# A change to a kernel

A Trainium2 kernel in Tile. Each change is traced through the code before it is run; then its result is given, and at the end why.

## The reference

~~~python
import numpy as np
import jax
import jax.numpy as jnp
def _softmax(x, axis=-1):
    return jax.nn.softmax(x, axis=axis)
def _gelu(x):
    return jax.nn.gelu(x, approximate=True)
def _silu(x):
    return jax.nn.silu(x)
def _sigmoid(x):
    return jax.nn.sigmoid(x)
def _layernorm(x, axis=-1, eps=1e-05):
    m = jnp.mean(x, axis=axis, keepdims=True)
    v = jnp.var(x, axis=axis, keepdims=True)
    return (x - m) / jnp.sqrt(v + eps)
def _scatter_add(tgt, idx, src, axis=0):
    return tgt.at[idx].add(src)
def _segment_sum(src, seg, n):
    return jax.ops.segment_sum(src, seg, n)
kernel_name = 'mk_prb_d1_jaxref_r2_e63069'
def setup_inputs(seed: int=0):
    np.random.seed(seed)
    _w = jnp.asarray
    def _L0_attn_setup():
        import jax, jax.numpy as jnp
        import numpy as np
        B, N, DM, H = (1, 1024, 512, 16)
        CURV = 1.0
        key = jax.random.key(seed)
        ks = jax.random.split(key, 5)
        s = 1.0 / np.sqrt(DM)
        x = jax.random.normal(ks[0], (B, N, DM), dtype=jnp.float32)
        Wq = jax.random.uniform(ks[1], (DM, DM), jnp.float32, -s, s)
        Wk = jax.random.uniform(ks[2], (DM, DM), jnp.float32, -s, s)
        Wv = jax.random.uniform(ks[3], (DM, DM), jnp.float32, -s, s)
        Wo = jax.random.uniform(ks[4], (DM, DM), jnp.float32, -s, s)
        return {'x': x, 'Wq': Wq, 'Wk': Wk, 'Wv': Wv, 'Wo': Wo}
    _L0_attn_in = _L0_attn_setup()
    def _L0_ffn_setup():
        import jax, jax.numpy as jnp
        import numpy as np
        INT4_QMAX = 7.0
        def simulate_quantize_int4(w):
            scale = jnp.max(jnp.abs(w)) / INT4_QMAX
            q = jnp.clip(jnp.round(w / scale), -8.0, 7.0)
            return q * scale
        key = jax.random.key(seed)
        k_x, k_w, k_bias, k_a, k_b = jax.random.split(key, 5)
        d_in, features, rank = (512, 512, 16)
        x = jax.random.normal(k_x, (4, 4096, d_in), dtype=jnp.float32)
        kernel = jax.random.normal(k_w, (d_in, features), dtype=jnp.float32)
        bias = jax.random.normal(k_bias, (features,), dtype=jnp.float32)
        a = jax.random.normal(k_a, (d_in, rank), dtype=jnp.float32) * (1.0 / np.sqrt(d_in))
        b = jax.random.normal(k_b, (rank, features), dtype=jnp.float32) * 0.01
        return {'x': x, 'kernel': kernel, 'bias': bias, 'a': a, 'b': b}
    _L0_ffn_in = _L0_ffn_setup()
    _d = {'L0_attn_x': _L0_attn_in['x'], 'L0_attn_Wq': _L0_attn_in['Wq'], 'L0_attn_Wk': _L0_attn_in['Wk'], 'L0_attn_Wv': _L0_attn_in['Wv'], 'L0_attn_Wo': _L0_attn_in['Wo'], 'L0_ffn_kernel': _L0_ffn_in['kernel'], 'L0_ffn_bias': _L0_ffn_in['bias'], 'L0_ffn_a': _L0_ffn_in['a'], 'L0_ffn_b': _L0_ffn_in['b']}
    _x0 = _d['L0_attn_x']
    _d['L0_attn_x'] = jax.random.normal(jax.random.fold_in(jax.random.key(seed), 1), (8, 1024, 512), dtype=_x0.dtype)
    del _x0
    return _d
def reference(L0_attn_x, L0_attn_Wq, L0_attn_Wk, L0_attn_Wv, L0_attn_Wo, L0_ffn_kernel, L0_ffn_bias, L0_ffn_a, L0_ffn_b):
    def _L0_attn_ref(x, Wq, Wk, Wv, Wo):
        import jax, jax.numpy as jnp
        import numpy as np
        B, N, DM, H = (1, 1024, 512, 16)
        CURV = 1.0
        b, n, d = x.shape
        hd = d // H
        def split_heads(t):
            return t.reshape(b, n, H, hd).transpose(0, 2, 1, 3)
        q = split_heads(x @ Wq.T)
        k = split_heads(x @ Wk.T)
        v = split_heads(x @ Wv.T)
        q_norm_sq = jnp.sum(q * q, axis=-1, keepdims=True)
        k_norm_sq = jnp.sum(k * k, axis=-1)[:, :, None, :]
        qk = jnp.einsum('bhnd,bhmd->bhnm', q, k)
        diff_sq = jnp.maximum(q_norm_sq + k_norm_sq - 2.0 * qk, 0.0)
        denom = jnp.maximum((1.0 - CURV * q_norm_sq) * (1.0 - CURV * k_norm_sq), 1e-06)
        cosh_arg = jnp.maximum(1.0 + 2.0 * CURV * diff_sq / denom, 1.0)
        distance = jnp.where(cosh_arg > 1.0, jnp.arccosh(jnp.maximum(cosh_arg, 1.0 + 1e-12)), 0.0)
        attn = jax.nn.softmax(-distance, axis=-1)
        out = jnp.einsum('bhnm,bhmd->bhnd', attn, v)
        out = out.transpose(0, 2, 1, 3).reshape(b, n, d)
        return out @ Wo.T
    def _L0_ffn_ref(x, kernel, bias, a, b):
        import jax, jax.numpy as jnp
        import numpy as np
        INT4_QMAX = 7.0
        def simulate_quantize_int4(w):
            scale = jnp.max(jnp.abs(w)) / INT4_QMAX
            q = jnp.clip(jnp.round(w / scale), -8.0, 7.0)
            return q * scale
        w = simulate_quantize_int4(kernel)
        y = jnp.einsum('bsd,df->bsf', x, w) + bias
        lora = jnp.einsum('bsr,rf->bsf', jnp.einsum('bsd,dr->bsr', x, a), b)
        return y + lora
    x = L0_attn_x
    xn = _layernorm(x, axis=-1)
    x = x + _L0_attn_ref(xn, L0_attn_Wq, L0_attn_Wk, L0_attn_Wv, L0_attn_Wo) + _L0_ffn_ref(xn, L0_ffn_kernel, L0_ffn_bias, L0_ffn_a, L0_ffn_b)
    return x
_drawn_inputs = setup_inputs
def setup_inputs(seed=0):
    import zlib
    import numpy as np
    out = dict(_drawn_inputs(seed))
    spreads = {}
    factors = {'L0_attn_Wq': 8.0,
     'L0_attn_Wk': 8.0,
     'L0_attn_Wv': 8.0,
     'L0_attn_Wo': 8.0,
     'L0_ffn_a': 8.0,
     'L0_ffn_b': 8.0}
    for name, (base, spread) in spreads.items():
        noise = np.random.default_rng([zlib.crc32(name.encode()), seed]).standard_normal(out[name].shape)
        drawn = base * np.exp(spread * noise) if base else spread * noise
        out[name] = jnp.asarray(drawn.astype(out[name].dtype))
    for name, factor in factors.items():
        out[name] = (out[name] * factor).astype(out[name].dtype)
    return out
~~~

## The kernel

This version passes the check below. Parts that the changes do not touch are left out, as marked.

~~~python
import concourse.bass as bass
import concourse.tile as tile
from collections import deque
from concourse import mybir
from concourse._compat import with_exitstack
from concourse.masks import make_identity
F32 = mybir.dt.float32
F32R = mybir.dt.float32r
AF = mybir.ActivationFunctionType
ALU = mybir.AluOpType
AX = mybir.AxisListType
P = 128
HD = 32
N = 1024
HALF = 512
KT = 8
D = 512
DC = 4
LN_EPS = 1e-5
ROUND = 12582912.0
# ... lines 21 to 26 stand in the diff
class Fast:
    def __init__(self, ctx, tc, x, WqT, WkT, WvT, WoT, Wf, bias, laT, lb, out, least):
        self.tc, self.nc = tc, tc.nc
        self.x, self.out, self.least = x, out, least
        self.W = dict(q=WqT, k=WkT, v=WvT, o=WoT, f=Wf)
        self.bias, self.laT, self.lb = bias, laT, lb
        self.B = x.shape[0] // N
        self.const = ctx.enter_context(tc.tile_pool(name="const", bufs=1))
        self.pool = ctx.enter_context(tc.tile_pool(name="work", bufs=1))
        self.dram = ctx.enter_context(tc.tile_pool(name="dram", bufs=2, space=bass.MemoryType.DRAM))
# ... lines 37 to 45 stand in the diff
    def m(self, shape):
        self.uid += 1
        tag = "m"
        if self.prologue:
            self.flip = (self.flip + 1) % 4
            if self.flip:
                return self.ps.tile([P, 2 * HALF], F32, tag="psc", name=f"mp_{self.uid}", bufs=3)[
# ... lines 53 to 61 stand in the diff
        make_identity(nc, self.ident)
# ... lines 63 to 69 stand in the diff
            c = self.const.tile([P, 1], F32, tag=name, name=name)
            nc.gpsimd.memset(c, value)
            return c
        self.b_zero = constant(0.0, "b_zero")
        self.b_one = constant(1.0, "b_one")
        self.b_m1 = constant(-1.0, "b_m1")
        self.b_eps = constant(LN_EPS, "b_eps")
        self.fg = self.const.tile([64, 4], F32, tag="fg", name="fg")
        for rows, values in ((slice(0, 32), (0.0, 2.0, 2.0, 0.0)), (slice(32, 64), (1.0, 0.0, 0.0, 1.0))):
            for i, v in enumerate(values):
                nc.gpsimd.memset(self.fg[rows, i : i + 1], v)
        self.norm_min = self.const.tile([64, P], F32, tag="norm_min", name="norm_min")
        nc.gpsimd.memset(self.norm_min, 3e38)
    def split_weight(self, which, scratch, layout):
        nc = self.nc
        w = self.t([P, DC, D], "opq", 2)
        hi = self.t([P, DC, D], "opk", 2)
        src = self.W[which].rearrange("(c p) o -> p c o", p=P)
        for c in range(DC):
            nc.scalar.dma_start(w[:, c, :], src[:, c, :])
        if which == "f":
            self.quantise(w)
        nc.scalar.activation(r_(hi), w, AF.Copy)
        nc.vector.tensor_tensor(r_(w), w, hi, ALU.subtract)
        for i, part in enumerate((hi, w)):
            layout(scratch, i, part)
    def quantise(self, wf):
# ... lines 97 to 103 left out
        row = self.m([1, P])
# ... lines 105 to 109 left out
        scale = self.t([P, 1], "q_scale")
# ... lines 111 to 120 left out
        for c in range(DC):
            ab = self.m([P, D])
            nc.tensor.matmul(ab, la[:, c * P : (c + 1) * P], lb, start=True, stop=True)
            nc.vector.scalar_tensor_tensor(wf[:, c, :], wf[:, c, :], scale, ab, ALU.mult, ALU.add)
    def weights_qk(self):
        nc, dram = self.nc, self.dram
        self.wqk_d = dram.tile([DC, P, 2, 2, DC, P], F32, tag="wqk_d", name="wqk_d", bufs=1)
        for i, which in enumerate("qk"):
            def layout(d, j, part, i=i):
                for g in range(DC):
                    nc.sync.dma_start(d[g, :, i, j, :, :], part[:, :, g * P : (g + 1) * P])
            self.split_weight(which, self.wqk_d, layout)
    def weights_v(self):
        nc, dram = self.nc, self.dram
        self.wv_d = dram.tile([2, P, 2, DC, 2 * P], F32, tag="wv_d", name="wv_d", bufs=1)
        def layout(d, j, part):
            for h in range(2):
                nc.sync.dma_start(d[h, :, j, :, :], part[:, :, h * 2 * P : (h + 1) * 2 * P])
        self.split_weight("v", self.wv_d, layout)
    def weights_big(self):
        nc, dram = self.nc, self.dram
        self.big_d = {}
        for which in "fo":
            self.big_d[which] = dram.tile([P, 2, DC, D], F32, tag=f"w{which}_d", name=f"w{which}_d", bufs=1)
            def layout(d, j, part):
# ... lines 146 to 164 stand in the diff
    def passes(self, po, lhs, rhs, last=True):
        nc = self.nc
        n = 0
        for c in range(DC):
            for i, j in ((0, 0), (0, 1), (1, 0)):
                nc.tensor.matmul(po, r_(lhs(i, c)), r_(rhs(j, c)), start=(n == 0), stop=(last and n == 11))
# ... lines 171 to 181 stand in the diff
        xts = [self.xin[b, t] for t in (2 * k, 2 * k + 1)]
        for j, xt in enumerate(xts):
            stats = self.t([P, nc.vector.BN_STATS_DIM], "stats", 2)
            nc.vector.bn_stats(stats, xt)
# ... lines 186 to 194 stand in the diff
        nc.vector.tensor_scalar(nt, nt, -0.5, 1.5, ALU.mult, ALU.add)
        nc.vector.tensor_tensor(rs, rs, nt, ALU.mult)
# ... lines 197 to 204 stand in the diff
            self.xnT = self.t([P, 2, DC, N], "xnT")
        xnT = self.xnT
        xt = self.xin.pop((b, t))
        ptr = self.m([P, DC * P])
        for c in range(DC):
            nc.tensor.transpose(ptr[:, c * P : (c + 1) * P], xt[:, c * P : (c + 1) * P], self.ident)
            yield 0.11
# ... lines 212 to 218 stand in the diff
        nc.scalar.copy(r_(hi), src)
# ... lines 220 to 330 stand in the diff
        nc = self.nc
# ... lines 332 to 347 stand in the diff
        for k in range(2):
            part = vs[:, k * P : (k + 1) * P]
# ... lines 350 to 359 stand in the diff
                nc.tensor.matmul(
                    pv[hf * 64 : (hf + 1) * 64, i : i + 1],
                    vs[:, i * 64 : (i + 1) * 64],
                    self.ones[:, 0:1],
                    start=True,
                    stop=True,
                )
                yield 0.16
        yield None
# ... lines 369 to 389 stand in the diff
        yield T_MM
        n = 0
        for c in range(DC):
            for i, j in ((0, 0), (0, 1), (1, 0)):
# ... lines 394 to 431 stand in the diff
        opq, opk = self.ops[pair]
        psc = self.ps.tile([P, N], F32, tag="psc", name=f"psc_{i}", bufs=3)
        for hf in range(2):
            cols = slice(hf * HALF, (hf + 1) * HALF)
            nc.tensor.matmul(
# ... lines 437 to 466 stand in the diff
        if kt == 0:
            self.pav[pair] = self.ps.tile([P, HALF], F32, tag="pav", name=f"pav_{pair}", bufs=1)
        pav = self.pav[pair]
        v = self.v[b, g // 2][g % 2]
        for hf in range(2):
            for hh in range(2):
                q = hf * 2 + hh
                c0 = pr * 64 + hh * HD
                nc.tensor.matmul(
                    pav[q * HD : (q + 1) * HD, :],
                    v[:, kt, c0 : c0 + HD],
                    self.w[pair * 16 + kt * 2 + hh][:, hf * HALF : (hf + 1) * HALF],
                    start=(kt == 0),
                    stop=(kt == KT - 1),
                )
    def den_item(self, pair, part):
        nc = self.nc
        pd = self.m([P, HALF])
        for k in range(2):
            for hf in range(2):
                for hh in range(2):
                    q = hf * 2 + hh
                    ws = self.ws[pair, part * 2 + k, hh]
                    nc.tensor.matmul(
                        pd[q * HD : (q + 1) * HD, :],
                        self.ones[:, 0:HD],
                        ws[:, hf * HALF : (hf + 1) * HALF],
                        start=(k == 0),
                        stop=(k == 1),
                    )
                    yield 0.235
        yield None
        ds = self.t([P, HALF], "ds", 2)
        nc.scalar.copy(ds, pd)
# ... lines 501 to 558 stand in the diff
            items.append((b0, due, cost, f, args))
        for b in range(B):
            s = b * S
# ... lines 562 to 596 stand in the diff
        def drain(gen):
            for c in gen:
                if c is None:
                    self.now += 1
# ... lines 601 to 654 stand in the diff
                if due <= i + 160:
# ... lines 656 to 666 stand in the diff
                    if it[3] == self.den_item:
                        urgent = None
                c = next(cur, "end")
# ... lines 670 to 682 stand in the diff
        nc.sync.dma_start(row, mn)
        one = self.t([1, 1], "mn1")
        nc.vector.tensor_reduce(one, row, AX.X, ALU.min)
        nc.vector.tensor_scalar(one, one, NORM_LEAST, None, ALU.is_ge)
        nc.sync.dma_start(self.least, one)
@with_exitstack
def fast_block(ctx, tc, *args):
    Fast(ctx, tc, *args).run()
def kernel(**inputs):
    import numpy as np
    import concourse.bacc as bacc
    from concourse.bass_utils import run_bass_kernel_spmd
    x = np.asarray(inputs["L0_attn_x"])
    B, N_, D_ = x.shape
    def transposed(name):
        return np.ascontiguousarray(np.asarray(inputs[name]).T)
    arrays = {
        "x": np.ascontiguousarray(x.reshape(B * N_, D_)),
# ... lines 701 to 705 left out
        "bias": np.ascontiguousarray(inputs["L0_ffn_bias"]).reshape(1, D_),
# ... lines 707 to 710 left out
    args = [
        nc.dram_tensor(f"in_{n}", a.shape, mybir.dt.from_np(a.dtype), kind="ExternalInput").ap()
        for n, a in arrays.items()
    ]
    args.append(nc.dram_tensor("out_0", (B * N_, D_), F32, kind="ExternalOutput").ap())
    args.append(nc.dram_tensor("least", (1, 1), F32).ap())
# ... lines 717 to 729 left out
~~~

## The check

Each version is built for the chip and then run in the instruction-level simulator with its race detector on. The run must end, and the outputs must be finite and agree with the reference within bounds. A version can fail by a data race, a semaphore race, a deadlock, NaN or inf, wrong values, a read of memory that it has not written, or a refusal by the build. The simulator fills memory that was never written with NaN and refuses most reads of bytes that still belong to an earlier tile. Tile gives a tile its slot at its first write; tiles of one tag take their slots in the order in which the code first writes them, while other ready work may be reordered; a deadlock over slots is found when the kernel is built.

## Change 1, to the kernel above

~~~diff
--- before.py
+++ after.py
@@ -21,6 +21,9 @@
 SQRT_SET = 3
 KR = 102
 NORM_LEAST = 16.0
+CAP = 2.4
+LAG = 6
+W = 11
 T_MM = 0.216
 def r_(ap):
     return ap.bitcast(F32R)
@@ -37,9 +40,10 @@
         self.ps = ctx.enter_context(tc.tile_pool(name="ps", bufs=1, space=bass.MemoryType.PSUM))
         self.uid = 0
         self.events = {}
-        self.now = -1000
+        self.now = -200
         self.prologue = True
         self.flip = 0
+        self.stalls = 0
     def t(self, shape, tag, bufs=1, pool=None):
         self.uid += 1
         return (pool or self.pool).tile(shape, F32, tag=tag, name=f"{tag}_{self.uid}", bufs=bufs)
@@ -53,9 +57,12 @@
                     : shape[0], : shape[1]
                 ]
         return self.ps.tile(shape, F32, tag=tag, name=f"m_{self.uid}", bufs=1)
+    def after(self, steps, f, *args):
+        self.events.setdefault(max(self.now + steps, self.now + 1), []).append((f, args))
     def at(self, step, f, *args):
-        assert step > self.now, (step, self.now)
-        self.events.setdefault(step, []).append((f, args))
+        self.after(step - self.now, f, *args)
+    def dma(self, steps, dst, src):
+        self.after(steps, lambda: self.nc.sync.dma_start(dst, src))
     def setup(self):
         nc = self.nc
         self.ident = self.const.tile([P, P], F32, tag="ident", name="ident")
@@ -63,7 +70,7 @@
         self.head_sum = self.const.tile([P, HD], F32, tag="head_sum", name="head_sum")
         nc.gpsimd.memset(self.head_sum, 0.0)
         for h in range(4):
-            nc.gpsimd.memset(self.head_sum[h * HD : (h + 1) * HD, h : h + 1], 1.0)
+            nc.gpsimd.memset(self.head_sum[h * HD : (h + 1) * HD, 8 * h : 8 * h + 1], 1.0)
         self.ones = self.const.tile([P, P], F32, tag="ones", name="ones")
         nc.gpsimd.memset(self.ones, 1.0)
         def constant(value, name):
@@ -146,19 +153,21 @@
                 nc.sync.dma_start(d[:, j, :, :], part)
             self.split_weight(which, self.big_d[which], layout)
         self.bias2 = self.const.tile([2, D], F32, tag="bias2", name="bias2")
-        b0 = self.t([1, D], "row", 6)
-        b1 = self.t([1, D], "row", 6)
+        b0 = self.t([1, D], "row", 3)
+        b1 = self.t([1, D], "row", 3)
         nc.scalar.dma_start(b0, self.bias)
         nc.vector.tensor_copy(r_(b1), b0)
         nc.vector.tensor_tensor(r_(b0), b0, b1, ALU.subtract)
         nc.sync.dma_start(self.bias2[0:1, :], b1)
         nc.sync.dma_start(self.bias2[1:2, :], b0)
-    def load_wqk(self, g):
-        self.wqk = self.t([P, 2, 2, DC, P], "wqk")
-        self.nc.sync.dma_start(self.wqk, self.wqk_d[g])
-    def load_wv(self, h):
-        self.wv = self.t([P, 2, DC, 2 * P], "wv")
-        self.nc.sync.dma_start(self.wv, self.wv_d[h])
+    def load_w(self, kind, n):
+        w = self.t([P, 2 * 2 * DC * P], "wst")
+        if kind == "qk":
+            self.wqk = w.rearrange("p (w i c o) -> p w i c o", w=2, i=2, c=DC)
+            self.nc.sync.dma_start(self.wqk, self.wqk_d[n])
+        else:
+            self.wv = w.rearrange("p (i c o) -> p i c o", i=2, c=DC)
+            self.nc.sync.dma_start(self.wv, self.wv_d[n])
     def load_big(self, which):
         self.big = self.t([P, 2, DC, D], "big")
         self.nc.sync.dma_start(self.big, self.big_d[which])
@@ -171,11 +180,14 @@
                 n += 1
                 yield
     def ln_load(self, b, k):
-        for t in (2 * k, 2 * k + 1):
-            xt = self.t([P, D], "row", 6)
-            r0 = b * N + t * P
-            self.nc.sync.dma_start(xt, self.x[r0 : r0 + P, :])
-            self.xin[b, t] = xt
+        xt = self.t([P, 2, D], "row", 3)
+        self.nc.sync.dma_start(xt, self.tokens(self.x, b, 2 * k))
+        for j in range(2):
+            self.xin[b, 2 * k + j] = xt[:, j, :]
+    @staticmethod
+    def tokens(ap, b, t):
+        r0 = b * N + t * P
+        return ap[r0 : r0 + 2 * P, :].rearrange("(t p) d -> p t d", p=P)
     def ln_stats(self, b, k):
         nc = self.nc
         mv = self.t([P, 2, 2], "mv", 2)
@@ -186,9 +198,14 @@
             nc.vector.bn_aggr(mv[:, j, :], stats)
         rs = self.t([P, 2], "rs", 2)
         ve = self.t([P, 2], "ve", 2)
+        nc.vector.tensor_scalar(ve, mv[:, :, 1], LN_EPS, None, ALU.add)
+        self.after(1, self.ln_root, b, k, mv, rs, ve, xts)
+    def ln_root(self, b, k, mv, rs, ve, xts):
+        self.nc.scalar.activation(rs, ve, AF.Sqrt)
+        self.after(1, self.ln_apply, b, k, mv, rs, ve, xts)
+    def ln_apply(self, b, k, mv, rs, ve, xts):
+        nc = self.nc
         nt = self.t([P, 2], "nt_", 2)
-        nc.vector.tensor_scalar(ve, mv[:, :, 1], LN_EPS, None, ALU.add)
-        nc.scalar.activation(rs, ve, AF.Sqrt, bias=self.b_zero)
         nc.vector.reciprocal(rs, rs)
         nc.vector.tensor_tensor(nt, rs, rs, ALU.mult)
         nc.vector.tensor_tensor(nt, nt, ve, ALU.mult)
@@ -197,8 +214,16 @@
         for j, xt in enumerate(xts):
             nc.vector.tensor_scalar(xt, xt, mv[:, j, 0:1], rs[:, j : j + 1], ALU.subtract, ALU.mult)
         self.normed |= {(b, 2 * k), (b, 2 * k + 1)}
+    def ln_start(self, b):
+        for k in range(2):
+            self.ln_load(b, k)
+            self.after(3 + k, self.ln_stats, b, k)
+        yield 0.0
     def ln_item(self, b, t):
         nc = self.nc
+        if t == 0 and b:
+            self.ln_load(b, 2)
+            self.after(2, self.ln_stats, b, 2)
         while (b, t) not in self.normed:
             yield None
         if t == 0:
@@ -212,7 +237,7 @@
         yield None
         if t == 1:
             self.ln_load(b, 3)
-            self.at(self.now + 2, self.ln_stats, b, 3)
+            self.after(2, self.ln_stats, b, 3)
         src = ptr.rearrange("p (c j) -> p c j", c=DC)
         hi = xnT[:, 0, :, t * P : (t + 1) * P]
         lo = xnT[:, 1, :, t * P : (t + 1) * P]
@@ -220,111 +245,114 @@
         nc.vector.tensor_tensor(r_(lo), src, hi, ALU.subtract)
     def project_item(self, b, g, w, hf):
         nc = self.nc
+        while self.chains < b * DC + g:
+            yield None
         if w == 0 and hf == 0:
             self.raw = [self.t([P, N], f"raw{i}") for i in range(2)]
-            self.n2 = self.t([64, N], "hi")
-            self.sq = {}
+            self.sq = [self.t([P, N], "w", W) for _ in range(2)]
         raw, wqk, xnT = self.raw, self.wqk, self.xnT
         pp = self.m([P, HALF])
         cols = slice(hf * HALF, (hf + 1) * HALF)
         for _ in self.passes(pp, lambda i, c: wqk[:, w, i, c, :], lambda i, c: xnT[:, i, c, cols]):
             yield T_MM
         if w == 1 and hf == 1:
-            bg = b * DC + g + 1
-            if bg < self.B * DC:
-                self.load_wqk(bg % DC)
+            if g in (0, 2):
+                self.load_w("v", g // 2)
+            elif g == 1 or b + 1 < self.B:
+                self.load_w("qk", (g + 1) % DC)
         yield None
-        sq = self.t([P, HALF], "sq", 2)
-        self.sq[w] = sq
-        nc.scalar.activation(sq, pp, AF.Square, bias=self.b_zero)
+        nc.scalar.activation(self.sq[w][:, cols], pp, AF.Square)
         nc.vector.tensor_scalar(raw[w][:, cols], pp, 1.0 if w else -2.0, None, ALU.mult)
-    def square_sums_item(self, b, g, hf):
-        nc = self.nc
-        sq, n2 = self.sq, self.n2
-        pn = self.m([64, HALF])
+    def square_sums_item(self, b, g):
+        nc = self.nc
+        pn = self.m([P, HALF])
+        for hf in range(2):
+            for w in range(2):
+                q = w * 2 + hf
+                nc.tensor.matmul(
+                    pn[q * HD : (q + 1) * HD, :],
+                    self.head_sum,
+                    self.sq[w][:, hf * HALF : (hf + 1) * HALF],
+                    start=True,
+                    stop=True,
+                )
+                yield 0.235
+        yield None
+        n2 = self.t([P, HALF], "w", W)
+        nc.scalar.copy(n2, pn)
+        self.after(1, self.norm_rows, dict(raw=self.raw, n2=n2, bg=(b, g)))
+    def norm_rows(self, st):
+        nq = self.dram.tile([2, 4, 2, HALF], F32, tag="nq", name=f"nq_{self.now}", bufs=2)
         for w in range(2):
-            nc.tensor.matmul(pn[w * HD : (w + 1) * HD, :], self.head_sum, sq[w], start=True, stop=True)
-            yield 0.46
-        yield None
-        nc.vector.tensor_copy(n2[:, hf * HALF : (hf + 1) * HALF], pn)
-        if hf == 1:
-            raw = self.raw
-            n = self.now
-            self.nt = self.t([64, P], "nt")
-            for w in range(2):
-                nc.sync.dma_start(
-                    self.nt[w * 32 : (w + 1) * 32, :], n2[w * HD : w * HD + 4, :].rearrange("h (s j) -> h s j", j=P)
-                )
-            st = dict(raw=raw, nt=self.nt, bg=(b, g))
-            self.at(n + 2, self.norms, st)
+            src = st["n2"][w * 64 : (w + 1) * 64 : 8, :]
+            self.nc.sync.dma_start(nq[w].rearrange("h f j -> f h j"), src)
+        st["box"] = self.t([64, 7, P], "w", W)
+        nt = st["nt"] = st["box"][:, 0, :]
+        self.nc.sync.dma_start(nt, nq.rearrange("w h f (s j) -> (w h f s) j", j=P))
+        self.after(3, self.norms, st)
     def norms(self, st):
         nc = self.nc
         nt = st["nt"]
         nc.vector.tensor_tensor(self.norm_min, self.norm_min, nt, ALU.min)
         fg = self.fg
-        xy = self.t([64, 2, P], "nxy")
-        hi = self.t([64, 2, P], "nhi")
-        lo, r = xy, hi[:, 0, :]
+        xy = st["box"][:, 1:3, :]
+        lh = st["box"][:, 3:7, :].rearrange("p (l e) j -> p l e j", l=2)
+        hi = lh[:, 1, :, :]
+        r = hi[:, 0, :]
         nc.vector.tensor_scalar(r, nt, 1.0, None, ALU.subtract)
         nc.vector.reciprocal(r, r)
         nc.vector.tensor_scalar(xy[:, 0, :], nt, fg[:, 1:2], fg[:, 0:1], ALU.mult, ALU.add)
         nc.vector.tensor_scalar(xy[:, 1, :], nt, fg[:, 3:4], fg[:, 2:3], ALU.mult, ALU.add)
         for i in range(2):
             nc.vector.tensor_tensor(xy[:, i, :], xy[:, i, :], r, ALU.mult)
-        nb = self.dram.tile([2, 4, N], F32, tag="nb", name=f"nb_{self.now}", bufs=2)
-        nd = self.dram.tile([2, 6, 4, N], F32, tag="nd", name=f"nd_{self.now}", bufs=2)
+        nc.vector.tensor_copy(r_(hi), xy)
+        nc.vector.tensor_tensor(r_(lh[:, 0, :, :]), xy, hi, ALU.subtract)
+        st["xy"], st["lh"] = xy, lh
+        self.after(1, self.spread, st)
+    def spread(self, st):
+        nc = self.nc
+        nb = self.dram.tile([2, 2, 4, N], F32, tag="nb", name=f"nb_{self.now}", bufs=2)
+        nc.sync.dma_start(nb.rearrange("e w h (s j) -> (w h s) e j", j=P), st["xy"])
+        st["bc"] = [self.t([P, N], "w", W) for _ in range(2)]
         for w in range(2):
-            rows = slice(w * 32, (w + 1) * 32)
-            nc.sync.dma_start(nb[w].rearrange("h (s j) -> (h s) j", j=P), xy[rows, 1 - w, :])
-        nc.vector.tensor_copy(r_(hi), xy)
-        nc.vector.tensor_tensor(r_(lo), xy, hi, ALU.subtract)
-        for w, parts in ((0, (hi, lo, hi)), (1, (hi, hi, lo))):
-            rows = slice(w * 32, (w + 1) * 32)
-            for i, part in enumerate(parts):
-                dst = nd[w, 2 * i : 2 * i + 2].rearrange("e h (s j) -> (h s) e j", j=P)
-                nc.sync.dma_start(dst, part[rows, :, :])
-        st["nd"] = nd
-        st["nb"] = nb
-        st["od"] = self.dram.tile([2, 2, P, N], F32, tag="od", name=f"od_{self.now}", bufs=2)
-        n = self.now
-        self.spread(st, 0)
-        self.at(n + 3, self.scale, st, 0)
-    def spread(self, st, w):
-        bc = self.t([P, N], "hi")
-        for h in range(4):
-            self.nc.sync.dma_start(bc[h * HD : (h + 1) * HD, :], st["nb"][w, h].partition_broadcast(HD))
-        st["bc"] = bc
+            nc.sync.dma_start(st["bc"][w], nb[1 - w, w].unsqueeze(1).to_broadcast([4, HD, N]))
+        nd = st["nd"] = self.dram.tile([8, 2, 4, N], F32, tag="nd", name=f"nd_{self.now}", bufs=2)
+        dst = nd.rearrange("e w h (s j) -> (w h s) e j", j=P)
+        lh = st["lh"]
+        nc.sync.dma_start(dst[:, 0:4, :], lh.rearrange("p l e j -> p (l e) j"))
+        for i in (1, 0):
+            nc.sync.dma_start(dst[:, 6 - 2 * i : 8 - 2 * i, :], lh[:, i, :, :])
+        st["od"] = self.dram.tile([2, 3, P, N], F32, tag="od", name=f"od_{self.now}", bufs=2)
+        self.after(3, self.scale, st, 0)
+        self.after(4, self.scale, st, 1)
     def scale(self, st, w):
-        nc = self.nc
         raw = st["raw"][w]
-        nc.gpsimd.tensor_tensor(raw, raw, st["bc"], ALU.mult)
-        hi = self.t([P, N], "hi")
-        nc.scalar.copy(r_(hi), raw)
-        nc.sync.dma_start(st["od"][w, 0], hi)
-        n = self.now
-        self.at(n + 1, self.scale_lo, st, w, hi)
-    def scale_lo(self, st, w, hi):
-        nc = self.nc
-        raw = st["raw"][w]
-        nc.gpsimd.tensor_tensor(r_(raw), raw, hi, ALU.subtract)
-        nc.sync.dma_start(st["od"][w, 1], raw)
-        if w == 0:
-            self.spread(st, 1)
-            self.at(self.now + 2, self.scale, st, 1)
-            return
-        b, g = st["bg"]
-        pr = (b * DC + g) * 2
-        self.at(max(self.now + 1, pr * 16 - 15), self.operands, st, 0, pr)
-        self.at(max(self.now + 2, pr * 16 + 1), self.operands, st, 1, pr + 1)
+        self.nc.vector.tensor_tensor(raw, raw, st["bc"][w], ALU.mult)
+        self.after(1, self.scale_hi, st, w)
+    def scale_hi(self, st, w):
+        hi = st["bc"][w]
+        self.nc.scalar.copy(r_(hi), st["raw"][w])
+        dst = st["od"][w, 1 - w : 3 - w].rearrange("i p n -> p i n")
+        self.dma(1, dst, hi.unsqueeze(1).to_broadcast([P, 2, N]))
+        self.after(1, self.scale_lo, st, w)
+    def scale_lo(self, st, w):
+        raw, hi = st["raw"][w], st["bc"][w]
+        self.nc.vector.tensor_tensor(r_(raw), raw, hi, ALU.subtract)
+        self.dma(1, st["od"][w, 2 * w], raw)
+        if w == 1:
+            self.chains += 1
+            b, g = st["bg"]
+            pr = (b * DC + g) * 2
+            self.after(2, self.waiting.extend, [(st, 0, pr), (st, 1, pr + 1)])
     def operands(self, st, i, pair):
         nc = self.nc
         ops = []
         for w, tag in ((0, "opq"), (1, "opk")):
             op = self.t([KR, 2, N], tag, 2)
-            for j, part in enumerate((0, 0, 1) if w == 0 else (0, 1, 0)):
-                src = st["od"][w, part, i * 64 : (i + 1) * 64, :].rearrange("(h d) n -> d h n", h=2)
-                nc.sync.dma_start(op[j * HD : (j + 1) * HD, :, :], src)
-            nc.sync.dma_start(op[96:KR, :, :], st["nd"][w, :, 2 * i : 2 * i + 2, :])
+            for hh in range(2):
+                h = 2 * i + hh
+                nc.sync.dma_start(op[0:96, hh, :], st["od"][w, :, h * HD : (h + 1) * HD, :])
+            nc.sync.dma_start(op[96:KR, :, :], st["nd"][2 * w : 2 * w + 6, w, 2 * i : 2 * i + 2, :])
             ops.append(op)
         self.ops[pair] = ops
     def value_item(self, b, h, t):
@@ -332,16 +360,21 @@
         if t == 0:
             self.v[b, h] = [self.t([P, KT, P], "v", 3) for _ in range(2)]
         v, xnT, wv = self.v[b, h], self.xnT, self.wv
-        pv = self.m([P, 2 * P])
-        toks = slice(t * P, (t + 1) * P)
-        for _ in self.passes(pv, lambda i, c: xnT[:, i, c, toks], lambda i, c: wv[:, i, c, :]):
-            yield T_MM / 2
-        if t == KT - 1:
-            self.load_wv(1 - h)
+        pv = self.m([P, 2 * 2 * P])
+        for j in range(2):
+            toks = slice((t + j) * P, (t + j + 1) * P)
+            po = pv[:, j * 2 * P : (j + 1) * 2 * P]
+            for _ in self.passes(po, lambda i, c: xnT[:, i, c, toks], lambda i, c: wv[:, i, c, :]):
+                yield T_MM / 2
+        if t == KT - 2:
+            self.load_w("qk", 1 + 2 * h)
         yield None
+        src = pv.rearrange("p (j k d) -> p j k d", j=2, k=2)
         for k in range(2):
-            nc.vector.tensor_copy(v[k][:, t, :], pv[:, k * P : (k + 1) * P])
-    def value_sum_item(self, b, h):
+            nc.scalar.copy(v[k][:, t : t + 2, :], src[:, :, k, :])
+        if t == KT - 2:
+            self.after(1, self.value_sum, b, h)
+    def value_sum(self, b, h):
         nc = self.nc
         v = self.v[b, h]
         vs = self.t([P, 2 * P], "ds", 2)
@@ -350,10 +383,10 @@
             nc.gpsimd.tensor_tensor(part, v[k][:, 0, :], v[k][:, 1, :], ALU.add)
             for t in range(2, KT):
                 nc.gpsimd.tensor_tensor(part, part, v[k][:, t, :], ALU.add)
-        yield 0.0
-        yield None
-        yield None
-        yield None
+        self.vs[b, h] = vs
+    def value_sum_item(self, b, h):
+        nc = self.nc
+        vs = self.vs.pop((b, h))
         pv = self.m([P, 4])
         for i in range(4):
             for hf in range(2):
@@ -369,21 +402,15 @@
         sv = self.t([P, 4], "sv", 2)
         nc.vector.tensor_copy(sv, pv)
         self.sv[b, h] = sv
-    def ffn_load(self, b, t):
-        xr = self.t([P, D], "row", 6)
-        r0 = b * N + t * P
-        self.nc.sync.dma_start(xr, self.x[r0 : r0 + P, :])
-        return xr
     def ffn_item(self, b, t):
         nc = self.nc
         if t == 0:
-            self.park[b] = self.dram.tile([KT, P, D], F32, tag="park", name=f"park_{b}", bufs=2)
+            self.park[b] = self.dram.tile([KT // 2, P, 2, D], F32, tag="park", name=f"park_{b}", bufs=2)
         xnT, big = self.xnT, self.big
-        xr = self.ffn_load(b, t)
-        if t == KT - 2 and b + 1 < self.B:
-            for k in range(2):
-                self.at(self.now + 1, self.ln_load, b + 1, k)
-                self.at(self.now + 4 + k, self.ln_stats, b + 1, k)
+        if t % 2 == 0:
+            self.xr = self.t([P, 2, D], "row", 3)
+            nc.sync.dma_start(self.xr, self.tokens(self.x, b, t))
+        xr = self.xr[:, t % 2, :]
         po = self.m([P, D])
         toks = slice(t * P, (t + 1) * P)
         nc.tensor.matmul(po, r_(self.ones2), r_(self.bias2), start=True, stop=False)
@@ -394,38 +421,39 @@
                 nc.tensor.matmul(po, r_(xnT[:, i, c, toks]), r_(big[:, j, c, :]), start=False, stop=(n == 11))
                 n += 1
                 yield T_MM
-        if t == KT - 1:
+        if t == KT - 1 and b:
             self.load_big("o")
         yield None
-        if t == KT - 1 and b + 1 < self.B:
-            self.at(self.now + 1, self.ln_load, b + 1, 2)
-            self.at(self.now + 3, self.ln_stats, b + 1, 2)
         nc.vector.tensor_tensor(xr, po, xr, ALU.add)
-        nc.sync.dma_start(self.park[b][t], xr)
+        if t % 2:
+            self.dma(1, self.park[b][t // 2], self.xr)
     def out_load(self, b, t):
         nc = self.nc
+        if t % 2 == 0:
+            self.pk[b, t] = self.t([P, 2, D], "row", 3)
+            nc.sync.dma_start(self.pk[b, t], self.park[b][t // 2])
         aT = self.t([P, 2, DC, P], "aT", 2)
-        nc.sync.dma_start(aT, self.attn[b][t])
-        pk = self.t([P, D], "row", 6)
-        nc.sync.dma_start(pk, self.park[b][t])
-        self.out_in[b, t] = (aT, pk)
+        src = self.attn[b].rearrange("i (c p) n -> p i c n", p=P)
+        nc.sync.dma_start(aT, src[:, :, :, t * P : (t + 1) * P])
+        self.out_in[b, t] = aT
     def out_item(self, b, t):
         nc = self.nc
         if (b, t) not in self.out_in:
             self.out_load(b, t)
-        if t + 1 < KT:
+        if t + 1 < KT and t != 5:
             self.out_load(b, t + 1)
-        aT, pk = self.out_in.pop((b, t))
+        aT, pk = self.out_in.pop((b, t)), self.pk[b, t // 2 * 2]
+        row = pk[:, t % 2, :]
         big = self.big
         po = self.m([P, D])
         for _ in self.passes(po, lambda i, c: aT[:, i, c, :], lambda i, c: big[:, i, c, :]):
             yield T_MM
-        if t == KT - 1 and b + 1 < self.B:
+        if t == KT - 1 and b + 2 < self.B:
             self.load_big("f")
         yield None
-        nc.vector.tensor_tensor(pk, po, pk, ALU.add)
-        r0 = b * N + t * P
-        nc.sync.dma_start(self.out[r0 : r0 + P, :], pk)
+        nc.vector.tensor_tensor(row, po, row, ALU.add)
+        if t % 2:
+            self.dma(1, self.tokens(self.out, b, t - 1), self.pk.pop((b, t - 1)))
     def scores(self, i):
         nc = self.nc
         pair, kt, hh = i // 16, (i % 16) // 2, i % 2
@@ -437,30 +465,33 @@
                 psc[:, cols], r_(opk[:, hh, kt * P : (kt + 1) * P]), r_(opq[:, hh, cols]), start=True, stop=True
             )
         self.psc[i] = psc
+    @staticmethod
+    def on_pool(i):
+        return i % 8 in (1, 3, 5)
     def act1(self, i):
-        nc = self.nc
-        w = self.t([P, N], "w", 7)
-        self.w[i] = w
-        nc.scalar.activation(w, self.psc[i], AF.Relu, bias=self.b_zero)
+        self.w[i] = self.t([P, N], "w", W)
+        self.nc.scalar.activation(self.w[i], self.psc[i], AF.Relu)
     def mid(self, i):
         w = self.w[i]
-        if i % 8 not in (3, 6):
-            self.nc.vector.scalar_tensor_tensor(w, self.psc[i], 2.0, w, ALU.add, ALU.mult)
+        psc = self.psc[i]
+        self.s[i] = w
+        if self.on_pool(i):
+            self.s[i] = self.t([P, N], "w", W)
+            self.psc.pop(i)
+        self.nc.vector.scalar_tensor_tensor(self.s[i], psc, 2.0, w, ALU.add, ALU.mult)
     def act2(self, i):
-        w = self.w[i]
-        if i % 8 in (3, 6):
-            self.nc.scalar.activation(w, w, AF.Square, bias=self.b_one)
-            self.nc.scalar.activation(w, w, AF.Sqrt, bias=self.b_m1)
+        self.nc.scalar.activation(self.s[i], self.s[i], AF.Sqrt)
+    def weight(self, i):
+        w, s = self.w[i], self.s.pop(i)
+        if self.on_pool(i):
+            self.nc.gpsimd.tensor_tensor(w, w, s, ALU.subtract)
         else:
-            self.nc.scalar.activation(w, w, AF.Sqrt, bias=self.b_zero)
-    def weight(self, i):
-        self.nc.vector.scalar_tensor_tensor(self.w[i], self.psc.pop(i), 0.0, self.w[i], ALU.max, ALU.subtract)
+            self.nc.vector.scalar_tensor_tensor(w, self.psc.pop(i), 0.0, s, ALU.max, ALU.subtract)
     def presum(self, i):
         pair, kt, hh = i // 16, (i % 16) // 2, i % 2
-        if kt % 2 == 1:
-            ws = self.t([P, N], "ws", 5)
-            self.nc.gpsimd.tensor_tensor(ws, self.w[i - 2], self.w[i], ALU.add)
-            self.ws[pair, kt // 2, hh] = ws
+        ws = self.t([P, N], "ws", 5)
+        self.nc.gpsimd.tensor_tensor(ws, self.w[i - 2], self.w[i], ALU.add)
+        self.ws[pair, kt // 2, hh] = ws
     def average(self, pair, kt):
         nc = self.nc
         b, g, pr = pair // 8, (pair % 8) // 2, pair % 2
@@ -501,58 +532,61 @@
         if part == 0:
             self.dc[pair] = self.t([P, 2, 16], "dc", 2)
         dc = self.dc[pair]
-        for q in range(4):
-            nc.sync.dma_start(
-                dc[q * HD : (q + 1) * HD, part, :], ds[q * HD : q * HD + 1, :].rearrange("o (p j) -> o p j", j=16)
-            )
+        self.dma(1, dc[:, part, :], ds[0:P:HD, :])
         if part == 1:
-            self.at(self.now + 2, self.inverse, pair)
+            self.after(3, self.inverse, pair)
     def inverse(self, pair):
         nc = self.nc
         dc = self.dc.pop(pair)
         rec = self.t([P, 16], "rec", 2)
         nc.vector.scalar_tensor_tensor(rec, dc[:, 0, :], float(N), dc[:, 1, :], ALU.add, ALU.add)
         nc.vector.reciprocal(rec, rec)
+        self.after(1, self.inverse_rows, pair, rec)
+    def inverse_rows(self, pair, rec):
+        nc = self.nc
         rd = self.dram.tile([4, HALF], F32, tag="rd", name=f"rd_{pair}", bufs=2)
         nc.sync.dma_start(rd.rearrange("q (p j) -> (q p) j", j=16), rec)
         rb = self.t([P, HALF], "ds", 2)
-        for q in range(4):
-            nc.sync.dma_start(rb[q * HD : (q + 1) * HD, :], rd[q].partition_broadcast(HD))
-        self.at(self.now + 3, self.normalise, pair, rb)
+        nc.sync.dma_start(rb, rd.unsqueeze(1).to_broadcast([4, HD, HALF]))
+        self.after(3, self.normalise, pair, rb)
     def evacuate(self, pair):
-        nc = self.nc
         b, g, pr = pair // 8, (pair % 8) // 2, pair % 2
         o = self.t([P, HALF], "o", 1)
         sv = self.sv[b, g // 2]
         i = (g % 2) * 2 + pr
-        nc.vector.tensor_scalar(o, self.pav.pop(pair), sv[:, i : i + 1], None, ALU.add)
+        self.nc.scalar.activation(o, self.pav.pop(pair), AF.Identity, bias=sv[:, i : i + 1])
         self.o[pair] = o
     def normalise(self, pair, rb):
-        nc = self.nc
+        o = self.o.pop(pair)
+        self.nc.vector.tensor_tensor(o, o, rb, ALU.mult)
+        self.after(1, self.normalise_hi, pair, o)
+    def normalise_hi(self, pair, o):
+        hi = self.t([P, HALF], "oh", 1)
+        self.nc.scalar.copy(r_(hi), o)
+        self.after(1, self.normalise_lo, pair, o, hi)
+    def normalise_lo(self, pair, o, hi):
         b, g, pr = pair // 8, (pair % 8) // 2, pair % 2
         if pair % 8 == 0:
-            self.attn[b] = self.dram.tile([KT, P, 2, DC, P], F32, tag="attn", name=f"attn_{b}", bufs=2)
-        o = self.o.pop(pair)
-        hi = self.t([P, HALF], "oh", 1)
-        nc.gpsimd.tensor_tensor(o, o, rb, ALU.mult)
-        nc.scalar.copy(r_(hi), o)
-        nc.gpsimd.tensor_tensor(r_(o), o, hi, ALU.subtract)
-        for hf in range(2):
-            for j, part in enumerate((hi, o)):
-                dst = self.attn[b][hf * 4 : (hf + 1) * 4, pr * 64 : (pr + 1) * 64, j, g, :].rearrange("t p j -> p t j")
-                nc.sync.dma_start(dst, part[hf * 64 : (hf + 1) * 64, :].rearrange("p (t j) -> p t j", j=P))
+            self.attn[b] = self.dram.tile([2, D, N], F32, tag="attn", name=f"attn_{b}", bufs=2)
+        self.nc.vector.tensor_tensor(r_(o), o, hi, ALU.subtract)
+        r0 = g * P + pr * 64
+        for j, part in enumerate((hi, o)):
+            self.dma(1, self.attn[b][j, r0 : r0 + 64, :].rearrange("p (f j) -> f p j", f=2), part)
     def run(self):
         nc = self.nc
-        self.ops, self.v, self.sv, self.park, self.attn, self.out_in = {}, {}, {}, {}, {}, {}
+        self.ops, self.v, self.vs, self.sv, self.park, self.attn, self.out_in = {}, {}, {}, {}, {}, {}, {}
+        self.s = {}
         self.psc, self.w, self.ws, self.pav, self.dc, self.o = {}, {}, {}, {}, {}, {}
         B = self.B
         S = 128
-        self.xin, self.normed = {}, set()
+        self.xin, self.normed, self.chains = {}, set(), 0
+        self.waiting, self.pk = [], {}
         for k in range(3):
             self.ln_load(0, k)
         self.setup()
         self.ones2 = self.ones[0:2, :]
         self.weights_qk()
+        self.weights_v()
         T = B * S
         items = deque()
         def add(b0, due, cost, f, *args):
@@ -562,35 +596,49 @@
             for t in range(KT):
                 add(-10000, s - 28, 0.44, self.ln_item, b, t)
             def project(g):
-                nb, due = s + g * 32 - 30, s + g * 32 - 16
+                nb, due = -10000, s + g * 32 - 18
                 for hf in range(2):
                     for w in range(2):
                         add(nb, due, 12 * T_MM, self.project_item, b, g, w, hf)
-                    add(nb, due, 0.92, self.square_sums_item, b, g, hf)
+                add(nb, due, 0.94, self.square_sums_item, b, g)
             def value(h):
-                for t in range(KT):
-                    add(-10000, s + 64 * h - 3, 6 * T_MM, self.value_item, b, h, t)
+                for t in range(0, KT, 2):
+                    add(-10000, s + 64 * h - 3, 12 * T_MM, self.value_item, b, h, t)
+            def value_sum(h):
                 add(-10000, s + 64 * h + 4, 1.28, self.value_sum_item, b, h)
+            def project_out(t0, t1):
+                for t in range(t0, t1):
+                    add(s + 16, s + S - 42, 12 * T_MM, self.out_item, b - 1, t)
             def ffn(t0, t1):
                 for t in range(t0, t1):
-                    add(-10000, s + S - 36, 13 * T_MM, self.ffn_item, b, t)
+                    add(-10000, s + S - 60, 13 * T_MM, self.ffn_item, b, t)
+            last = b + 1 == B
             project(0)
+            if b > 1:
+                for t in (6, 7):
+                    add(-10000, s - 4, 12 * T_MM, self.out_item, b - 2, t)
             value(0)
             project(1)
+            value_sum(0)
+            ffn(0, 4)
+            project(2)
+            ffn(4, 7)
+            value(1)
+            ffn(7, 8)
+            value_sum(1)
+            if b == 0:
+                add(-10000, s + S - 42, 0.0, self.ln_start, b + 1)
             if b:
-                for t in range(KT):
-                    add(s + 20, s + 44, 12 * T_MM, self.out_item, b - 1, t)
-            project(2)
-            value(1)
-            ffn(0, 2)
+                project_out(0, 2)
             project(3)
-            ffn(2, 8)
+            if b:
+                project_out(2, 8 if last else 5)
+            if b and not last:
+                add(-10000, s + S - 42, 0.0, self.ln_start, b + 1)
+                project_out(5, 6)
         for k in range(3):
             self.ln_stats(0, k)
-        self.load_wqk(0)
-        n_first = 8 + 6
-        self.now = -200
-        done_weights = False
+        self.load_w("qk", 0)
         def run_events():
             for f, args in self.events.pop(self.now, ()):
                 f(*args)
@@ -601,54 +649,71 @@
                     run_events()
         for k in range(8):
             drain(items.popleft()[3](0, k))
-        for k in range(6):
+        for k in range(5):
             it = items.popleft()
             drain(it[3](*it[4]))
-        self.weights_v()
-        self.load_wv(0)
-        for k in range(9):
+        for k in range(4):
             it = items.popleft()
             drain(it[3](*it[4]))
-        while any(k <= -15 for k in self.events):
+        while len(self.waiting) < 2:
             self.now += 1
             run_events()
+        self.now += 1
+        run_events()
+        self.operands(*self.waiting.pop(0))
         assert 0 in self.ops, (self.now, self.events.keys())
-        ev = [(k, fa) for k, fa in self.events.items()]
         self.weights_big()
         self.load_big("f")
         self.now = -1
-        self.events = {max(k, 0): fa for k, fa in ev}
+        before, self.events = self.events, {}
+        for k in sorted(before):
+            self.events.setdefault(max(k, 0), []).extend(before[k])
         self.prologue = False
         self.scores(0)
         cur = None
         credit = 0.0
         urgent = None
+        paused = False
         i = 0
-        while i < T + 4 or items or self.events or cur is not None:
-            self.now = i
-            run_events()
-            if i < T:
+        self.now = -1
+        while i < T + LAG or items or self.events or cur is not None:
+            self.now += 1
+            go = i + 1 >= T or (i + 1) // 16 in self.ops
+            if go and i < T:
                 self.act1(i)
-            if i + 1 < T:
-                self.scores(i + 1)
-            if i < T:
+                if i + 1 < T:
+                    self.scores(i + 1)
                 self.mid(i)
-            if 0 <= i - 1 < T:
+            if paused:
+                c = next(cur, "end")
+                paused = c is None
+                if c == "end":
+                    cur = None
+                elif c is not None:
+                    credit -= c
+            if go and 0 <= i - 1 < T:
                 self.act2(i - 1)
                 self.weight(i - 1)
-            if i % 2 and 0 <= i - 5 < T:
-                j = (i - 5) // 4 * 4 + 2 + (i - 5) % 4 // 2
-                self.presum(j)
-                if j % 8 == 7:
-                    items.appendleft((i, i + 1, 1.88, self.den_item, (j // 16, j % 16 // 8)))
-                    urgent = i + 2
-            av = i % 2 == 0 and 0 <= i - 4 < T
+            j = {5: 2, 7: 3, 0: 6, 1: 7}.get(i % 8)
+            if go and j is not None:
+                j = i - {2: 3, 3: 4, 6: 2, 7: 2}[j]
+                if 0 <= j < T:
+                    self.presum(j)
+                    if j % 8 == 7:
+                        items.appendleft((i, i + 200, 0.0, self.den_item, (j // 16, j % 16 // 8)))
+                        urgent = i + 4
+            av = go and i % 2 == 0 and 0 <= i - LAG < T
             if av:
-                j = (i - 4) // 2
+                j = (i - LAG) // 2
                 pair, kt = j // KT, j % KT
                 self.average(pair, kt)
                 if kt == KT - 1:
-                    self.at(i + 1, self.evacuate, pair)
+                    self.after(1, self.evacuate, pair)
+            if self.waiting and self.waiting[0][2] * 16 - 15 <= i:
+                self.operands(*self.waiting.pop(0))
+            run_events()
+            if not go:
+                self.stalls += 1
             rate, cum = 0.0, 0.0
             for b0, due, cost, f, args in items:
                 cum += cost
@@ -656,11 +721,11 @@
                     rate = max(rate, cum / max(due - i, 1))
                 else:
                     break
-            credit += rate + (-0.47 if av else 0.47) if i < T else 1e9
-            credit = min(credit, 4.0) if i < T else 1e9
-            while credit > 0 or urgent is not None and i >= urgent:
+            credit = min(credit + rate + 0.235, 6.0) if i < T else 1e9
+            spent = 0.47 if av else 0.0
+            while not paused and (credit > 0 and (spent < CAP or i >= T) or urgent is not None and i >= urgent):
                 if cur is None:
-                    if not items or items[0][0] > i:
+                    if not items or items[0][0] > i - 0:
                         break
                     it = items.popleft()
                     cur = it[3](*it[4])
@@ -670,13 +735,16 @@
                 if c == "end":
                     cur = None
                 elif c is None:
+                    paused = True
                     break
                 else:
                     credit -= c
-            i += 1
-            if i == T:
+                    spent += c
+            i += go
+            if go and i == T:
                 for t in range(KT):
                     items.append((i + 16, i + 20, 12 * T_MM, self.out_item, (B - 1, t)))
+        import sys; print("stalls", self.stalls, file=sys.stderr)
         mn = self.t([64, 1], "mn")
         nc.vector.tensor_reduce(mn, self.norm_min, AX.X, ALU.min)
         row = self.t([1, 64], "mnr")
~~~

### Trace

1. Hunks in order.
- Constants `CAP`, `LAG = 6`, `W = 11`; `now = -200`; helpers `after`, `at`, `dma` (deferred emission).
- `head_sum`: column `8*h` per head.
- Tag "row": bufs 6 to 3, tiles `[P, 2, D]`; "wqk" and "wv" merge into "wst".
- `ln_stats` split in three; `bias=self.b_zero` dropped; `ln_start` new.
- `project_item` waits on `chains`; `sq` moves to tag "w".
- `square_sums_item`: four quadrants of one `pn`; `norm_rows`, DRAM `nq`, `box`.
- `norms`, `spread`, `scale*`, `operands`: new `nb`, `nd`, `od` layouts.
- `value_item` handles two token tiles; `value_sum` becomes an event.
- `ffn_item`, `out_load`, `out_item`: paired rows, new `park` and `attn` layouts, deferred stores.
- `act1`, `mid`, `act2`, `weight`, `presum`: GpSimd path, "w" bufs 7 to 11.
- `den_item` tail, `inverse`, `evacuate`, `normalise*`: merged DMAs, engine moves.
- `run`: item order, prologue, `go`, `paused`, presum timing.

2. SBUF per partition, in bytes. xnT 32768, opq 16384, opk 16384, w 11×4096 = 45056, ws 20480, row 3×4096 = 12288, wst 8192, big 16384, raw 8192, v 12288, ds 4096, o 2048, oh 2048, aT 8192: 204800. Constants: ident 512, ones 512, norm_min 512, head_sum 128, bias2 2048: 3712, giving 208512. The Trainium skill (SBUF — State Buffer) gives about 208 KiB usable. That leaves about 4,300 for tiny tiles (dc 256, mnr 256, rec 128, about twenty more of a few words) and for the tiles of `quantise`, whose lines are left out. Against the old version: added 16384 ("w"); removed wv 8192, hi 4096, sq 4096, nt, nxy, nhi 2560, total 18944. The total shrinks by 2560. PSUM stays at psc 6 banks, pav 1, m 1; the new `pv` is `[P, 512]` fp32, one bank.

3. Norm layout. `pn` quadrant `q = w*2+hf` holds head h at row `8h`. `n2[w*64:(w+1)*64:8]` therefore lists rows `hf*32+8h` in order (f, h), matching `"h f j -> f h j"`. Reading `(w h f s) j` gives partition `w*32+h*8+f*4+s`, the same `(w h s)` order with eight blocks that `spread` uses. The partition-stepped sources here and in `ds[0:P:HD, :]` step in dim 0 of a DMA pattern. The Trainium skill (DMA: Bandwidth & Descriptors) says the DGE takes the partition from dim 0, and warns only of partition steps in later dims. Whether the builder accepts a stepped dim 0 is not printed.

4. Operand rows. `lh[:,0]` is lo, `lh[:,1]` is hi. `nd` rows 0:4 are lo0, lo1, hi0, hi1; i=1 writes 4:6 with hi; i=0 writes 6:8 with lo. For w=0, rows 0:6 read lo, hi, hi; for w=1, rows 2:8 read hi, hi, lo. The products are lo·hi, hi·hi, hi·lo. `od[0]`: hi in 1:3, lo in 0; `od[1]`: hi in 0:2, lo in 2; the same three products, every slab written once. `bc[w]` reads `nb[1-w, w]`, element `1-w` as before. `box` columns 0, 1:3, 3:7 are all written before their reads, and `r` is consumed before `hi` overwrites it.

5. Weight formula. `w = relu(p)`, `s = sqrt((p+2)·w)`; both paths give `relu(p) − s`. `on_pool` frees `psc` in `mid` after its last read is emitted.

6. Presum timing. i%8=5 gives j=i−3 (2); 7 gives i−4 (3); 0 gives i−2 (6); 1 gives i−2 (7). `weight(i-1)` is emitted earlier in the same step, so `w[j]` and `w[j-2]` are final. Tag "ws" has 5 slots: four of a group, j=10 takes the fifth at i=13, j=11 needs a release at i=15. The den item is queued at i=9 with `urgent = 13`, so its matmuls are emitted by about step 13 or 14, ahead of that write.

7. Tag "w", 11 slots: can a first write wait on a release emitted later? Main loop: `average` at even i releases `w[i-6]`, `w[i-5]`. At even i, `act1` makes `w[i-6..i]` live, seven tiles, plus one `s`: eight. The chain adds `sq`×2, then `n2` (three), then `box`, then `bc`×2 (box and bc, three; box's last readers are the `nd` DMAs of the same `spread`). `while self.chains < b*DC+g` keeps the next `sq` out until `scale_lo(w=1)`. The hi store from `bc[1]` is emitted as an event in that same step. The peak is 8+3 = 11, exactly the slot count. In `spread`, the `bc` writes precede the `nd` DMAs that release `box`, and this is inside the eleven.

8. Tag "wst", one slot. Order for a batch: project(0) with qk0, load v0, value(0), load qk1, project(1), load qk2, project(2), load v1, value(1), load qk3, project(3), load qk0. Each load is emitted after the last matmul of the previous content. Items are serial, so each reads the right kind.

9. Tag "big". b=0: f, no "o" load. b=1: ffn with f, load o, out(0, 0..5); in b=2's list, after project(0), out(0, 6..7), then load f since `0+2 < B`. For b=7: out(5,7) loads f (7<8), ffn(7) loads o, out(6, 0..7) and out(7) keep o. `xnT` is not read by out items. The contents match every use.

10. Tag "row", three slots, for a middle batch. out t=1 preloads pk(2), pk(0) stores a step after. t=3 loads pk(4). t=4 ends, then `ln_start` takes two: pk(4) plus two makes three; pk(2)'s store follows t=3 by one step, and t=4 takes a pause first. t=5 skips the preload, and pk(4)'s store is emitted one step later. `ln_item(b+1, 0)` then loads k=2 into that slot; both sit on the sync queue. The pause resumes t=5's add at the step's start, and the item loop may emit `ln_load` in that step, before the store. The store is independent ready work, which Tile may order first, and it writes DRAM, not the tag. No cycle follows from the printed lines.

11. Deferred stores against readers. `attn` for pair 7 of batch b: `evacuate` near s+133, `normalise` waits on the den part 1 chain (queued at s+129, then +3, +1, +3, +1, +1, +1), finishing near s+144. Readers begin at `s+16` of the next batch only after ffn and value items, due up to s+68, so much later. The final batch is tighter: out items open at T+16 in `i`. den is queued at i=T+1 and, with credit 1e9, runs at once: the tail at T+2 or T+3, `inverse` +3, rows +1, `normalise` +3, hi, lo, store: about T+13, before T+16. `o` has one slot: `evacuate` of the next pair comes 16 steps later.

12. `self.vs.pop` and `sv`. project(1) lies between value(0) and value_sum(0), and ffn(7) pauses before value_sum(1), so `vs` exists; the event `after(1)` fires on the step of the resumed tail plus one. For h=1 the ffn item yields `None`, a step passes and events run before the pop. `sv[0,0]` is due at step 4, `evacuate(0)` near 21. Tag "ds" holds vs, ds and rb in two slots; vs stays live across project(1), while ds is released by its DMA three steps before `rb` is written, so one slot serves both.

13. Forecast. Layouts, products and weight sequences check out, and space shrinks. The riskiest places are the exactly full "w" tag, closed by `while self.chains < b * DC + g`, and the partition-stepped DMA sources. A slot deadlock or a build refusal remains possible; a pass is the likelier result.

Verdict before the run: it passes the check (chance of passing: 60 in 100).

### Result

The version passed the check.

## Why change 1 passed

A near version produced NaN or inf:

~~~text
NonfiniteError: od_14_915 has 32768 nan elements, 33.33333333333333%
~~~

From that version to this one:

~~~diff
--- before.py
+++ after.py
@@ -344,5 +344,5 @@
             b, g = st["bg"]
             pr = (b * DC + g) * 2
-            self.waiting += [(st, 0, pr), (st, 1, pr + 1)]
+            self.after(2, self.waiting.extend, [(st, 0, pr), (st, 1, pr + 1)])
     def operands(self, st, i, pair):
         nc = self.nc
@@ -422,5 +422,5 @@
                 n += 1
                 yield T_MM
-        if t == KT - 1:
+        if t == KT - 1 and b:
             self.load_big("o")
         yield None
@@ -449,5 +449,5 @@
         for _ in self.passes(po, lambda i, c: aT[:, i, c, :], lambda i, c: big[:, i, c, :]):
             yield T_MM
-        if t == KT - 1 and b + 1 < self.B:
+        if t == KT - 1 and b + 2 < self.B:
             self.load_big("f")
         yield None
~~~

The weakest place is the order in which the stores to `od` and their reader are written. Tile draws its dependencies from each tile's access history in the order the code is traced, so a read written before a write does not wait for it. The rule comes from the code: `dma` only queues the store as an event.

`scale_lo` for w=1 queues `self.dma(1, st["od"][w, 2 * w], raw)` for the next step. In `run`, `self.operands(*self.waiting.pop(0))` stands before `run_events()`. In the near version `self.waiting += [...]` took effect at once, so `operands` could be emitted before that store. In the prologue, one further `run_events()` came before `operands`, which covered the first chain. In the main loop nothing did once `self.waiting[0][2] * 16 - 15 <= i` held.

`operands` reads `st["od"][w, :, h * HD : (h + 1) * HD, :]`: 3×32×1024 = 98304 elements. One head's rows of an unwritten slab are 32×1024 = 32768, a third, as the message says. The missing slab is `od[1, 2]`: every other store to `od` is emitted no later than the step of `scale_lo` for w=1. The two `load_big` hunks of the diff change which weight `big` holds and do not touch `od`.

Here `self.after(2, self.waiting.extend, ...)` lists the pair at step +2, after the store at +1, so Tile orders the read behind it. On a chip (not run) the near version's read would not wait for that store and could take stale DRAM bytes.

The trace in hindsight. The pass was forecast without the line that decides it. Step 4 checked the layout of `od` but not when its stores are emitted against `operands`. Step 11 timed deferred stores only for `attn`, and step 13 ranked other risks.

Step 7 is false in "`average` at even i releases `w[i-6]`, `w[i-5]`" where i%8 = 6: `presum` reads `w[i-5]` again one step later (j=3 at i=7 reads `w[1]`). Seven main-loop tiles are live in that step, so the peak of eight stands.

Step 2 rested on the left-out tiles of `quantise`, and step 3 on unprinted builder behaviour. The pass settles, for the build and the simulator, the space, the stepped dim 0 in the DMAs, and the "w" and "row" slots.

To carry over. When a change defers DMA stores into later-step events, find the step and position at which each store is emitted and at which its first reader is emitted. Check that the flag or list releasing the reader is set only after the last store, in the main loop as well as the prologue.
